# A change to a kernel

A Trainium2 kernel in raw Bass for eight cores. Each change is traced through the code before it is run; then its result is given, and at the end why.

## The inputs

From the reference program:

~~~python
kernel_name = 'mk_adj_preln_d4_adj_r2_ec4d1a'
~~~

The reference program's inputs, by name, type and shape, before any split over the cores:

~~~text
x: float32 [8, 1024, 128]
adj: int32 [8, 1024, 1024]
nodemask: float32 [8, 1024]
L0_gnn_weight: float32 [3, 128, 128]
L0_gnn_w_ih: float32 [384, 128]
L0_gnn_w_hh: float32 [384, 128]
L0_gnn_b_ih: float32 [384]
L0_gnn_b_hh: float32 [384]
L1_gnn_Wq: float32 [128, 128]
L1_gnn_Wk: float32 [128, 128]
L1_gnn_Wv: float32 [128, 128]
L1_gnn_Wo: float32 [128, 128]
L1_gnn_bo: float32 [128]
L2_gnn_W: float32 [128, 128]
L2_gnn_a: float32 [256, 1]
L3_gnn_W: float32 [128, 128]
L3_gnn_a: float32 [256, 1]
~~~

## The kernel

This version passes the check below. Parts that the changes do not touch are left out, as marked.

~~~python
from contextlib import ExitStack
from itertools import zip_longest
import concourse.bass as bass
from concourse import mybir
F32, BF16, F16, I32 = mybir.dt.float32, mybir.dt.bfloat16, mybir.dt.float16, mybir.dt.int32
ACT = mybir.ActivationFunctionType
ALU = mybir.AluOpType
P = 128
G, N, D = 8, 1024, 128
T = N // P
HALF = N // 2
TH = T // 2
LAYERS = 3
HEADS, HD = 8, 16
PAIRS = HEADS // 2
SLOT = 32
Q_BLOCKS = (0, 0, 1, 0, 2, 1)
K_BLOCKS = (0, 1, 0, 2, 0, 1)
ROWS = HD * len(Q_BLOCKS)
PARTS = 3
SLOPE = 0.2
EPS = 1e-5
NO_EDGE = -float(2 ** 100)
LOWEST = -3.0e38
LOW_F2 = -float(2 ** 70)
NEWTON = 3
YBUFS, GBUFS = 8, 4
STEPS = 2 * T
RELUS_AHEAD = 4
TOP_AT = 5
NORM_FIRST = 10
WARM_START, WARM_QKV, WARM_SCORES, WARM_NORM, WARM_HALF, WARM_MAXIMA = 21, 14, 8, 20, 10, 9
WEXT = D + 3
PER_BANK = 3
STAGES = 4
H_SCALE = float(2 ** 12)
PROBS = 16
OW = 132
def build(nc, x, adj, adj_t, nodemask, w0_t, wih_t, whh_t, bih, bhh, wq, wk, wv, wo, wo_last, bo,
          gat_w, gat_wt, gat_a, gat_arep, ident, slot_sum, tile_of_row, out):
    with ExitStack() as ctx:
        def sb(name, shape, dt=F32):
            return ctx.enter_context(nc.sbuf_tensor(name, shape, dt))
        def sem(name):
            return ctx.enter_context(nc.semaphore(name))
        w0t_s = sb("w0t_s", [P, LAYERS, D])
        wih_s = sb("wih_s", [P, 3 * D])
        whh_s = sb("whh_s", [P, 3 * D])
        bih_s = sb("bih_s", [P, 3])
        bhh_s = sb("bhh_s", [P, 3])
        brz_s = sb("brz_s", [P, 3])
        nbz_s = sb("nbz_s", [P, 1])
        wq_s = sb("wq_s", [P, D])
        wk_s = sb("wk_s", [P, D])
        wv_s = sb("wv_s", [P, D])
        wo_s = sb("wo_s", [P, D])
        wo_last_s = sb("wo_last_s", [P, 2, D])
        bo_s = sb("bo_s", [P, D])
        gw_s = sb("gw_s", [P, 2, WEXT])
        ga_s = sb("ga_s", [P, 2, 2])
        warep_s = sb("warep_s", [P, 2, 2, P])
        ident_s = sb("ident_s", [P, P])
        identb_s = sb("identb_s", [P, P], BF16)
        slotsum_s = sb("slotsum_s", [P, P])
        row_tile_s = sb("row_tile_s", [PARTS * TH, TH])
        select_s = sb("select_s", [PARTS * TH, TH, P], BF16)
        alone_col = sb("alone_col", [P, T], BF16)
        alone_row = sb("alone_row", [TH, 2, P], BF16)
        top_parts = sb("top_parts", [P, 2, PARTS * TH], BF16)
        top_row = sb("top_row", [PARTS * TH, 2, P], BF16)
        mask_s = sb("mask_s", [P, T])
        edge01 = sb("edge01", [P, T, N], F16)
        noedge = sb("noedge", [P, T, N], BF16)
        noedge_t = sb("noedge_t", [P, T, N], BF16)
        stage = sb("stage", [P, STAGES, N], I32)
        xs = sb("xs", [P, T, D])
        xn = sb("xn", [P, T, D])
        hT = sb("hT", [P, N])
        stats = sb("stats", [P, T, 6])
        mv = sb("mv", [P, T, 2])
        nt1 = sb("nt1", [P, T]); nt2 = sb("nt2", [P, T]); nt3 = sb("nt3", [P, T])
        seed = sb("seed", [P, T], I32)
        h_parts = sb("h_parts", [P, 2, N], F16)
        work = sb("work", [P, PROBS, HALF])
        q_rows = sb("q_rows", [P, HEADS, N], BF16)
        k_rows = sb("k_rows", [P, HEADS, N], BF16)
        qp = sb("qp", [P, PARTS, N], BF16)
        kp = sb("kp", [P, PARTS, N], BF16)
        vp = sb("vp", [P, T, HEADS, SLOT])
        rowmax = sb("rowmax", [P, PAIRS, 2 * T])
        maxrest = sb("maxrest", [P, 2, 2 * T])
        maxpart = sb("maxpart", [P, 2, PARTS * 2 * T], BF16)
        maxrow = sb("maxrow", [PARTS * 2 * T, 2, P], BF16)
        pvs = sb("pvs", [P, 2, HALF])
        rl = sb("rl", [P, HALF])
        rcp = sb("rcp", [P, 4 * TH])
        ctxn = sb("ctxn", [P, PAIRS, HALF])
        junk = sb("junk", [P, 2, N], BF16)
        wh = sb("wh", [P, T, OW])
        fcol = sb("fcol", [P, T, 3])
        mf2 = sb("mf2", [P, T]); gx = sb("gx", [P, T]); gm = sb("gm", [P, T])
        rinv = sb("rinv", [P, T])
        psum = ctx.enter_context(nc.psum_tensor("banks", [P, 8, HALF], F32))
        halves = (slice(0, HALF), slice(HALF, N))
        quarters = (slice(0, HALF // 2), slice(HALF // 2, HALF))
        def two_banks(k):
            return psum[:, k:k + 2, :].rearrange("p a b -> p (a b)")
        workn = work[:, :, :].rearrange("p (a b) n -> p a (b n)", b=2)
        h_hi, h_lo = (h_parts[:, p, :] for p in range(2))
        garep_s = work[:, 0, :].rearrange("p (k c n) -> p k c n", k=2, c=2)
        gwt_s = work[:, 1, 0:2 * D].rearrange("p (k d) -> p k d", k=2)
        wfold_s = q_rows[:, 0:LAYERS, 0:2 * 3 * D].bitcast(F32)
        result = ctxn[:, 0:2, :].rearrange("p a n -> p (a n)")
        aggT, rT, zT, tT, nT, wT, zhT = (workn[:, k, :] for k in range(1, 8))
        hs = workn[:, 5, :]
        ctx_all = xn[:, :, :].rearrange("p t d -> p (t d)")
        f1row = qp[:, 0:2, :].rearrange("p a n -> p (a n)").bitcast(F32)
        gy, gp = work[:, 0:YBUFS, :], work[:, YBUFS:YBUFS + GBUFS, :]
        gup, gexp = work[:, 12:14, :], work[:, 14:16, :]
        bank_a, bank_b = ((0, 1), (2, 3)), ((2, 3), (0, 1))
        wh_banks = tuple((b[0], b[1], a[0]) for a, b in zip(bank_a, bank_b))
        WH_BANKS = len(wh_banks[0])
        f1_bank, f2_bank = (4, 7), (5, 6)
        last_sums, spread = 7, (4, 5, 6, 7)
        def score_bank(u):
            return (4, 7)[u % 2] if u < T else (4, 7, 5, 6)[u % 4]
        def sums(k, half):
            b = (bank_b, bank_a)[half][k][0]
            return psum[:, b:b + 2, 0:2 * OW].rearrange("p b (t c) -> p b t c", c=OW)
        gru_in, late_in = sem("gru_in"), sem("late_in")
        consts_ready, filled_s, folded, wfold_psum, wfold_ready = (
            sem(n) for n in ("consts_ready", "filled", "folded", "wfold_psum", "wfold_ready"))
        CONSTS, FILLS = 4, 5
        edge_ready = sem("edge_ready")
        x_in, stored = sem("x_in"), sem("stored")
        names = ("chain norm_ready turned hT_ready "
                 "hs_ready hnat_ready hi_ready lo_ready agg_ready aggT_ready hn_ready r_ready "
                 "n_ready z_ready rT_ready zT_ready wT_ready t_ready nT_ready h_ready back_ready "
                 "proj_ready part1_ready rest_ready part2_ready part3_ready rows0_in keys0_in rows_in maxpart_ready maxrow_ready rowmax_done "
                 "slot_ready slot_free v_psum v_ready score_ready prob_ready pv_done pair_saved "
                 "wh_psum wh_ready f2_ready f1_psum f1_ready fcol_saved alone_ready alone_psum alone_saved "
                 "small less_one top_ready top_psum toprow_ready gscore_ready relu_ready arg_ready gprob_ready "
                 "gpv_step gout_ready elu_out result_ready mask_in divided ctx_in rcp_ready spread_ready last_divided wo_ready gfold_ready").split()
        S = {n: sem(n) for n in names}
        stage_in = [sem(f"stage_in{k}") for k in range(STAGES)]
        stage_used = [sem(f"stage_used{k}") for k in range(STAGES)]
        max_in = [sem(f"max_in{hp}") for hp in range(PAIRS)]
        def row_uses(hp):
            return [("row", hp, t, a) for t in range(T) for a in range(2)] + [("max", hp)]
        pair_uses = []
        for hp in range(PAIRS):
            uses = row_uses(hp + 1) if hp + 1 < PAIRS else []
            pair_uses.append(uses + ([("sum", hp - 1)] if hp >= 1 else []))
        slot_order = row_uses(0) + sum(pair_uses, []) + [("sum", PAIRS - 1), ("wo",)]
        slot_at = {u: n for n, u in enumerate(slot_order)}
        def slot_bank(n):
            return 2 * (n % 4) if n < 2 * T else 2 * (n % 2)
        block = ctx.enter_context(nc.Block())
        gru_loads = [(ident_s[:], ident), (wih_s[:], wih_t), (w0t_s[:], w0_t.rearrange("l e d -> e l d")), (whh_s[:], whh_t),
                     (bih_s[:], bih), (bhh_s[:], bhh)]
        late_loads = [(wq_s[:], wq), (wk_s[:], wk), (wv_s[:], wv), (gwt_s, gat_wt), (ga_s[:], gat_a), (garep_s, gat_arep),
                      (wo_s[:], wo), (wo_last_s[:], wo_last), (bo_s[:], bo), (gw_s[:, :, 0:D], gat_w), (slotsum_s[:], slot_sum), (row_tile_s[:], tile_of_row)]
        FIRST_PAIR, OTHER_PAIRS = slice(0, 2), slice(2, HEADS)
        def rows_of(eng, heads, keys, parts, landed):
            blocks, src, dst = ((Q_BLOCKS, qp, q_rows), (K_BLOCKS, kp, k_rows))[keys]
            for part in parts:
                eng.wait_ge(S[("part1_ready", "part2_ready", "part3_ready")[part]], 2 * (keys + 1))
                for n, p in enumerate(blocks):
                    if p == part:
                        eng.dma_start(dst[n * HD:(n + 1) * HD, heads, :], src[HD * heads.start:HD * heads.stop, part, :]
                                      ).then_inc(S[landed], 16)
        @block.sync
        def _(sp):
            sp.dma_start(xs[:, :, :], x.rearrange("(t p) d -> p t d", p=P)).then_inc(x_in, 16)
            for n in range(2 * T):
                k, t = n % STAGES, n % T
                if n == STAGES // 2:
                    sp.wait_ge(gru_in, 16 * len(gru_loads))
                if n >= STAGES:
                    sp.wait_ge(stage_used[k], n // STAGES)
                sp.dma_start(stage[:, k, :], (adj, adj_t)[n // T][t * P:(t + 1) * P, :]).then_inc(stage_in[k], 16)
            sp.dma_start(mask_s[:, :], nodemask).then_inc(S["mask_in"], 16)
            rows_of(sp, FIRST_PAIR, 0, range(PARTS), "rows0_in")
            rows_of(sp, FIRST_PAIR, 1, range(1, PARTS), "rows0_in")
            for keys in range(2):
                rows_of(sp, OTHER_PAIRS, keys, range(PARTS), "rows_in")
            def contexts(hp):
                sp.wait_ge(S["divided"], hp + 1)
                for j in range(4):
                    row = (2 * hp + j // 2) * HD
                    sp.dma_start(ctx_all[row:row + HD, halves[j % 2]], ctxn[SLOT * j:SLOT * j + HD, hp, :]).then_inc(S["ctx_in"], 16)
            for hp in range(PAIRS):
                sp.wait_ge(S["maxrow_ready"], hp + 1)
                for p in range(PARTS):
                    sp.dma_start(q_rows[ROWS + p:ROWS + p + 1, 2 * hp:2 * hp + 2, :],
                                 maxrow[p * 2 * T:(p + 1) * 2 * T, hp % 2, :]).then_inc(max_in[hp], 16)
                if hp >= 2:
                    contexts(hp - 2)
            contexts(PAIRS - 2)
            for h in range(2):
                sp.wait_ge(S["result_ready"], h + 1)
                sp.dma_start(out.rearrange("(t p) d -> p t d", p=P)[:, h * TH:(h + 1) * TH, :],
                             result[:, halves[h]].rearrange("p (t d) -> p t d", t=TH)).then_inc(stored, 16)
            sp.wait_ge(stored, 2 * 16)
        @block.gpsimd
        def _(pool):
            filled = 0
            for dst, value in ((junk[:, 0, 0:HALF], 1.0), (vp[:, :, :, :], 0.0), (vp[:, :, :, HD:HD + 1], 1.0),
                               (k_rows[ROWS:ROWS + SLOT, :, :], -1.0), (wh[:, :, D:OW], 1.0)):
                if filled:
                    pool.wait_ge(filled_s, filled)
                pool.memset(dst, value).then_inc(filled_s, 1)
                filled += 1
            for n in range(T, 2 * T):
                k, t = n % STAGES, n % T
                pool.wait_ge(stage_in[k], 16 * (n // STAGES + 1))
                pool.tensor_scalar(noedge_t[:, t, :], stage[:, k, :], 0.0, NO_EDGE, ALU.is_le, ALU.mult
                                   ).then_inc(stage_used[k], 1)
            rows_of(pool, FIRST_PAIR, 1, (0,), "keys0_in")
            for h in range(2):
                pool.wait_ge(S["norm_ready"], 2 * T + (h + 1) * TH)
                x_h = xs[:, h * TH:(h + 1) * TH, :]
                pool.tensor_scalar(x_h, x_h, 1.0, None, ALU.subtract).then_inc(S["less_one"], 1)
        def stage_tiles_done(eng, upto):
            for k in range(STAGES):
                eng.wait_ge(stage_used[k], (upto - k + STAGES - 1) // STAGES)
        @block.vector
        def _(dve):
            v = nc.vector
            links = [0]
            def link(ins):
                links[0] += 1
                ins.then_inc(S["chain"], 1)
                dve.wait_ge(S["chain"], links[0])
            def chain():
                at = [0]
                def mark(ins):
                    links[0] += 1
                    ins.then_inc(S["chain"], 1)
                    at[0] = links[0]
                def before():
                    dve.wait_ge(S["chain"], at[0])
                return mark, before
            def normalise_steps(h, summed=False):
                ts = range(h * TH, (h + 1) * TH)
                c = slice(h * TH, (h + 1) * TH)
                mark, before = chain()
                if not summed:
                    for t in ts:
                        last = v.bn_stats(stats[:, t, :], xs[:, t, :])
                    mark(last)
                    yield
                    before()
                for t in ts:
                    last = v.bn_aggr(mv[:, t, :], stats[:, t, :])
                mark(last)
                yield
                before()
                mark(v.tensor_scalar(nt1[:, c], mv[:, c, 1], EPS, None, ALU.add))
                yield
                before()
                mark(v.tensor_scalar(seed[:, c], nt1[:, c].bitcast(I32), -0.5, float(0x5F3759DF), ALU.mult, ALU.add))
                y, y_next = seed[:, c].bitcast(F32), nt3[:, c]
                for _ in range(NEWTON):
                    yield
                    before()
                    mark(v.tensor_tensor(nt2[:, c], y, y, ALU.mult))
                    yield
                    before()
                    mark(v.scalar_tensor_tensor(out=nt2[:, c], in0=nt2[:, c], scalar=-0.5, in1=nt1[:, c],
                                                op0=ALU.mult, op1=ALU.mult))
                    yield
                    before()
                    mark(v.scalar_tensor_tensor(out=y_next, in0=nt2[:, c], scalar=1.5, in1=y,
                                                op0=ALU.add, op1=ALU.mult))
                    y, y_next = y_next, y
                yield
                before()
                for t in ts:
                    v.tensor_scalar(xn[:, t, :], xs[:, t, :], mv[:, t, 0:1], y[:, t - h * TH:t - h * TH + 1],
                                    ALU.subtract, ALU.mult).then_inc(S["norm_ready"], 1)
            def normalise(*hs, summed=False):
                for _ in zip_longest(*(normalise_steps(h, summed) for h in hs)):
                    pass
            def flat(tiles, h):
                return tiles[:, h * TH:(h + 1) * TH, :].rearrange("p t d -> p (t d)")
            dve.wait_ge(x_in, 16)
            normalise(0, 1)
            for h in range(2):
                dve.wait_ge(S["norm_ready"], TH * (h + 1))
                v.tensor_scalar(hs[:, halves[h]], flat(xn, h), 0.0, H_SCALE, ALU.max, ALU.mult).then_inc(S["hs_ready"], 1)
            dve.wait_ge(gru_in, 16 * len(gru_loads))
            v.tensor_copy(identb_s[:], ident_s[:]).then_inc(consts_ready, 1)
            v.tensor_tensor(brz_s[:], bih_s[:], bhh_s[:], ALU.add).then_inc(consts_ready, 1)
            dve.wait_ge(consts_ready, 2)
            v.tensor_scalar(nbz_s[:], brz_s[:, 1:2], -1.0, None, ALU.mult).then_inc(consts_ready, 1)
            for t in range(T):
                k = t % STAGES
                dve.wait_ge(stage_in[k], 16 * (t // STAGES + 1))
                v.tensor_scalar(edge01[:, t, :], stage[:, k, :], 0.0, None, ALU.not_equal).then_inc(edge_ready, 1)
                v.tensor_scalar(noedge[:, t, :], stage[:, k, :], 0.0, NO_EDGE, ALU.is_le, ALU.mult).then_inc(stage_used[k], 1)
                if t == 0:
                    for h in range(2):
                        dve.wait_ge(S["hi_ready"], h + 1)
                        v.tensor_tensor(h_lo[:, halves[h]], hs[:, halves[h]], h_hi[:, halves[h]], ALU.subtract
                                        ).then_inc(S["lo_ready"], 1)
            stage_tiles_done(dve, T)
            for l in range(LAYERS):
                for h in range(2):
                    c = halves[h]
                    if l:
                        dve.wait_ge(S["hi_ready"], 2 * l + h + 1)
                        v.scalar_tensor_tensor(out=h_lo[:, c], in0=psum[:, h, :], scalar=H_SCALE, in1=h_hi[:, c],
                                               op0=ALU.mult, op1=ALU.subtract).then_inc(S["lo_ready"], 1)
                for h in range(2):
                    c = halves[h]
                    dve.wait_ge(S["rT_ready"], 2 * l + h + 1)
                    dve.wait_ge(S["hn_ready"], 2 * l + h + 1)
                    link(v.scalar_tensor_tensor(out=tT[:, c], in0=psum[:, h, :], scalar=bhh_s[:, 2:3], in1=rT[:, c],
                                                op0=ALU.add, op1=ALU.mult))
                    dve.wait_ge(S["n_ready"], 2 * l + h + 1)
                    v.tensor_tensor(tT[:, c], psum[:, 2 + h, :], tT[:, c], ALU.add).then_inc(S["t_ready"], 1)
                    dve.wait_ge(S["zT_ready"], 2 * l + h + 1)
                    link(v.tensor_tensor(zhT[:, c], zT[:, c], hT[:, c], ALU.mult))
                    dve.wait_ge(S["nT_ready"], 2 * l + h + 1)
                    dve.wait_ge(S["wT_ready"], 2 * l + h + 1)
                    link(v.tensor_tensor(tT[:, c], nT[:, c], wT[:, c], ALU.mult))
                    v.tensor_tensor(hT[:, c], tT[:, c], zhT[:, c], ALU.add).then_inc(S["h_ready"], 1)
            for h in range(2):
                dve.wait_ge(S["back_ready"], h + 1)
                link(v.tensor_tensor(flat(xs, h), psum[:, h, :], flat(xs, h), ALU.add))
            normalise(0, 1)
            def rest_of(n):
                part, c, scale = (qp, kp)[n // 2], halves[n % 2], (HD ** -0.5, 1.0)[n // 2]
                dve.wait_ge(S["part1_ready"], n + 1)
                v.scalar_tensor_tensor(out=workn[:, n // 2, c], in0=psum[:, n, :], scalar=scale, in1=part[:, 0, c],
                                       op0=ALU.mult, op1=ALU.subtract).then_inc(S["rest_ready"], 1)
            def third_of(n):
                part, c = (qp, kp)[n // 2], halves[n % 2]
                dve.wait_ge(S["part2_ready"], n + 1)
                v.tensor_tensor(part[:, 2, c], workn[:, n // 2, c], part[:, 1, c], ALU.subtract).then_inc(S["part3_ready"], 1)
            for n in range(4):
                rest_of(n)
            for n in range(4):
                third_of(n)
            dve.wait_ge(late_in, 16 * len(late_loads))
            v.tensor_copy(select_s[:], row_tile_s[:, :, None].to_broadcast([PARTS * TH, TH, P])).then_inc(consts_ready, 1)
            def empty(use):
                n, kind = slot_at[use], use[0]
                bank = slot_bank(n)
                dve.wait_ge(S["slot_ready"], n + 1)
                if kind == "row":
                    _, hp, t, a = use
                    if n >= 2:
                        dve.wait_ge(S["slot_free"], n - 1)
                    v.tensor_tensor_reduce(junk[:, n % 2, :], two_banks(bank), noedge[:, t, :], 1.0, LOWEST,
                                           ALU.add, ALU.max, rowmax[:, hp, a * T + t:a * T + t + 1]
                                           ).then_inc(S["slot_free"], 1)
                elif kind == "max":
                    hp = use[1]
                    if hp >= 2:
                        dve.wait_ge(max_in[hp - 2], 16 * PARTS)
                    v.tensor_copy(maxrow[:, hp % 2, :], psum[0:PARTS * 2 * T, bank, :].bitcast(BF16)[:, 0:P]
                                  ).then_inc(S["slot_free"], 1)
                    dve.wait_ge(S["slot_free"], n + 1)
                    dve.sem_inc(S["maxrow_ready"], 1)
                elif kind == "sum":
                    hp = use[1]
                    if hp:
                        dve.wait_ge(S["slot_free"], slot_at[("sum", hp - 1)] + 1)
                    link(v.reciprocal(rl[:], psum[:, bank, :]))
                    v.tensor_tensor(ctxn[:, hp, :], pvs[:, hp % 2, :], rl[:], ALU.mult).then_inc(S["slot_free"], 1)
                    dve.wait_ge(S["slot_free"], n + 1)
                    dve.sem_inc(S["divided"], 1)
            def last_contexts():
                n = slot_at[("sum", PAIRS - 1)]
                hp = PAIRS - 1
                dve.wait_ge(S["slot_ready"], n + 1)
                link(v.reciprocal(rcp[:], psum[:, last_sums, 0:4 * TH]))
                v.tensor_copy(rl[:].rearrange("p (c r) -> p c r", r=SLOT), rcp[:, :, None].to_broadcast([P, 4 * TH, SLOT])
                              ).then_inc(S["rcp_ready"], 1)
                def divide(i):
                    c = slice(i * P, (i + 1) * P)
                    dve.wait_ge(S["spread_ready"], i + 1)
                    v.tensor_tensor(ctxn[:, hp, c], pvs[:, hp % 2, c], psum[:, spread[i], 0:P], ALU.mult).then_inc(S["last_divided"], 1)
                def add(i):
                    dve.wait_ge(S["wo_ready"], i + 1)
                    x_i = xs[:, i:T:TH, :]
                    link(v.tensor_tensor(x_i, psum[:, i, 0:2 * P].rearrange("p (h d) -> p h d", h=2), x_i, ALU.add))
                    for t in (i, i + TH):
                        last = v.bn_stats(stats[:, t, :], xs[:, t, :])
                    return last
                for i in range(TH):
                    divide(i)
                for i in range(TH):
                    last = add(i)
                link(last)
            def cut_maxima(hp):
                c = [maxpart[:, hp % 2, p * 2 * T:(p + 1) * 2 * T] for p in range(PARTS)]
                rest = maxrest[:, hp % 2, :]
                dve.wait_ge(S["slot_free"], slot_at[("row", hp, T - 1, 1)] + 1)
                link(v.tensor_copy(c[0], rowmax[:, hp, :]))
                link(v.tensor_tensor(rest, rowmax[:, hp, :], c[0], ALU.subtract))
                link(v.tensor_copy(c[1], rest))
                v.tensor_tensor(c[2], rest, c[1], ALU.subtract).then_inc(S["maxpart_ready"], 1)
            for use in slot_order[:-2]:
                if use[0] == "max":
                    cut_maxima(use[1])
                empty(use)
            dve.wait_ge(S["slot_free"], slot_at[("row", 0, T - 1, 1)] + 1)
            v.tensor_scalar(alone_col[:], rowmax[:, 0, 0:T], NO_EDGE / 2, NO_EDGE, ALU.is_lt, ALU.mult
                            ).then_inc(S["alone_ready"], 1)
            link(v.tensor_tensor(xs[:, :, :], xs[:, :, :], bo_s[:, None, :].to_broadcast([P, T, D]), ALU.add))
            last_contexts()
            normalise(0, 1, summed=True)
            for k in range(2):
                def row_maxima(t):
                    v.tensor_tensor_reduce(junk[:, t % 2, :], two_banks(f2_bank[0]), noedge[:, t, :], 1.0, LOW_F2,
                                           ALU.add, ALU.max, mf2[:, t:t + 1]).then_inc(S["rowmax_done"], 1)
                def maxima(half):
                    c = slice(half * TH, (half + 1) * TH)
                    part = [top_parts[:, half, p * TH:(p + 1) * TH] for p in range(PARTS)]
                    dve.wait_ge(S["rowmax_done"], k * T + (half + 1) * TH)
                    dve.wait_ge(S["fcol_saved"], WH_BANKS * (k + 1))
                    v.tensor_scalar(gm[:, c], mf2[:, c], SLOPE, None, ALU.mult).then_inc(S["small"], 1)
                    link(v.scalar_tensor_tensor(out=gx[:, c], in0=mf2[:, c], scalar=1.0 - SLOPE, in1=fcol[:, c, 0],
                                                op0=ALU.mult, op1=ALU.add))
                    dve.wait_ge(S["small"], 2 * k + half + 1)
                    link(v.scalar_tensor_tensor(out=gx[:, c], in0=gx[:, c], scalar=0.0, in1=gm[:, c], op0=ALU.max, op1=ALU.add))
                    link(v.tensor_copy(part[0], gx[:, c]))
                    link(v.tensor_tensor(gx[:, c], gx[:, c], part[0], ALU.subtract))
                    link(v.tensor_copy(part[1], gx[:, c]))
                    v.tensor_tensor(part[2], gx[:, c], part[1], ALU.subtract).then_inc(S["top_ready"], 1)
                def exponent(u):
                    dve.wait_ge(S["gscore_ready"], k * STEPS + u + 1)
                    dve.wait_ge(S["relu_ready"], k * STEPS + u + 1)
                    y = gy[:, u % YBUFS, :]
                    v.scalar_tensor_tensor(out=y, in0=psum[:, score_bank(u), :], scalar=fcol[:, u % T, 2:3], in1=y,
                                           op0=ALU.add, op1=ALU.add).then_inc(S["arg_ready"], 1)
                def epilogue_steps(half):
                    c = slice(half * TH, (half + 1) * TH)
                    o = sums(k, half)
                    mark, before = chain()
                    dve.wait_ge(S["gpv_step"], k * STEPS + (half + 1) * T)
                    mark(v.reciprocal(rinv[:, c].rearrange("p (b t) -> p b t", b=2), o[:, :, :, D]))
                    yield
                    before()
                    if k == 0:
                        dve.wait_ge(S["mask_in"], 16)
                        mark(v.tensor_tensor(rinv[:, c], rinv[:, c], mask_s[:, c], ALU.mult))
                        yield
                        before()
                    for b in range(2):
                        last = v.tensor_tensor(gup[:, half, b * 2 * D:(b + 1) * 2 * D].rearrange("p (t d) -> p t d", t=2),
                                               o[:, b, :, 0:D], rinv[:, half * TH + 2 * b:half * TH + 2 * b + 2, None].to_broadcast([P, 2, D]),
                                               ALU.mult)
                    last.then_inc(S["gout_ready"], 1)
                    yield
                    dve.wait_ge(S["gout_ready"], 2 * k + half + 1)
                    x_h = flat(xs, half)
                    if k == 0:
                        dve.wait_ge(S["less_one"], half + 1)
                        mark(v.scalar_tensor_tensor(out=x_h, in0=gup[:, half, :], scalar=0.0, in1=x_h, op0=ALU.max, op1=ALU.add))
                        yield
                        before()
                        dve.wait_ge(S["elu_out"], half + 1)
                        mark(v.scalar_tensor_tensor(out=x_h, in0=gexp[:, half, :], scalar=1.0, in1=x_h, op0=ALU.min, op1=ALU.add))
                        yield
                        before()
                    else:
                        v.scalar_tensor_tensor(out=result[:, halves[half]], in0=gup[:, half, :], scalar=0.0, in1=x_h,
                                               op0=ALU.max, op1=ALU.add).then_inc(S["result_ready"], 1)
                dve.wait_ge(S["f2_ready"], 2 * (k + 1))
                for t in range(TH):
# ... lines 475 to 482 left out
                for u in range(STEPS):
# ... lines 484 to 490 left out
                    elif u == T + 4:
                        for _ in range(3 if k == 0 else 2):
                            next(first_half, None)
                    elif u in (T + 5, T + 6):
                        next(first_half, None)
                for _ in first_half:
                    pass
                next_norm = normalise_steps(0) if k == 0 else iter(())
                for _ in range(NORM_FIRST):
                    next(next_norm, None)
                for _ in zip_longest(next_norm, epilogue_steps(1)):
                    pass
# ... lines 503 to 505 left out
        def _(act):
            a = nc.scalar
            def turn_in(k, banks=(0, 1), hs=(0, 1)):
                for h in hs:
                    act.wait_ge(S["turned"], 2 * k + h + 1)
                    a.activation(hT[:, h * HALF:(h + 1) * HALF], psum[:, banks[h], :], ACT.Relu).then_inc(S["hT_ready"], 1)
            for loads, landed in ((gru_loads, gru_in), (late_loads, late_in)):
                for dst, src in loads:
                    act.dma_start(dst, src).then_inc(landed, 16)
            for h in range(2):
                act.wait_ge(S["hs_ready"], h + 1)
                a.copy(h_hi[:, halves[h]], hs[:, halves[h]]).then_inc(S["hi_ready"], 1)
            turn_in(0)
            act.wait_ge(wfold_psum, 1)
            for l in range(LAYERS):
                a.copy(wfold_s[:, l, :], psum[:, 4 + l, 0:3 * D]).then_inc(wfold_ready, 1)
            act.wait_ge(consts_ready, 3)
            act.wait_ge(filled_s, FILLS)
            for l in range(LAYERS):
                if l:
# ... lines 526 to 548 left out
            def first_of(n):
                act.wait_ge(S["proj_ready"], n + 1)
                a.activation((qp, kp)[n // 2][:, 0, halves[n % 2]], psum[:, n, :], ACT.Copy,
                             scale=(HD ** -0.5, 1.0)[n // 2]).then_inc(S["part1_ready"], 1)
            def second_of(n):
                act.wait_ge(S["rest_ready"], n + 1)
                a.copy((qp, kp)[n // 2][:, 1, halves[n % 2]], workn[:, n // 2, halves[n % 2]]).then_inc(S["part2_ready"], 1)
# ... lines 556 to 559 left out
            act.wait_ge(S["v_psum"], 2)
            a.copy(vp[:, :, :, 0:HD], two_banks(4).rearrange("p (t h d) -> p t h d", t=T, h=HEADS)).then_inc(S["v_ready"], 1)
            for hp in range(PAIRS):
                for u in range(4 * T):
# ... lines 564 to 579 left out
            for k in range(2):
                turn_in(2 + k, bank_a[k], (0, 1) if k == 0 else (1,))
                def projected(b):
                    tiles = slice(b * PER_BANK, min((b + 1) * PER_BANK, T))
                    n = tiles.stop - tiles.start
                    return tiles, psum[:, wh_banks[k][b], 0:n * WEXT].rearrange("p (t c) -> p t c", c=WEXT)
                def columns(b):
                    act.wait_ge(S["wh_psum"], WH_BANKS * k + b + 1)
                    tiles, o = projected(b)
                    a.copy(fcol[:, tiles, :], o[:, :, D:WEXT]).then_inc(S["fcol_saved"], 1)
                def states(b):
                    tiles, o = projected(b)
                    a.copy(wh[:, tiles, 0:D], o[:, :, 0:D]).then_inc(S["wh_ready"], 1)
# ... lines 593 to 595 left out
                def relu(u):
                    if u >= YBUFS:
                        act.wait_ge(S["gprob_ready"], k * STEPS + u - YBUFS + 1)
                    a.activation(gy[:, u % YBUFS, :], f1row[:, halves[u // T]], ACT.Relu, bias=fcol[:, u % T, 1:2]
                                 ).then_inc(S["relu_ready"], 1)
                def top_rows(half):
                    act.wait_ge(S["top_psum"], 2 * k + half + 1)
                    a.copy(top_row[:, half, :], psum[0:PARTS * TH, bank_a[k][1], :].bitcast(BF16)[:, 0:P]
                           ).then_inc(S["toprow_ready"], 1)
# ... lines 605 to 635 left out
        def _(pe):
            mm = nc.tensor.matmul
            def keep_warm(n, bank, source=edge01[:, 0, :]):
                for _ in range(n):
                    mm(psum[:, bank, :], source[:, 0:P], source[:, 0:HALF], start=True, stop=True)
            def turn_out(k, banks=(0, 1), hs=(0, 1)):
                for h in hs:
                    for t in range(TH):
                        pe.wait_ge(S["norm_ready"], k * T + h * TH + t + 1)
                        last = nc.tensor.transpose(psum[:, banks[h], t * P:(t + 1) * P], xn[:, h * TH + t, :], ident_s[:])
                    last.then_inc(S["turned"], 1)
            pe.wait_ge(filled_s, 1)
            keep_warm(WARM_START, 2, junk[:, 0, :])
            pe.wait_ge(gru_in, 16 * len(gru_loads))
            for l in range(LAYERS):
# ... lines 651 to 653 left out
            def tiles_of(h):
                return range(h * TH, (h + 1) * TH)
            def natural(l, h):
                pe.wait_ge(S["h_ready"], 2 * (l - 1) + h + 1)
                for t in range(TH):
                    last = nc.tensor.transpose(psum[:, h, t * P:(t + 1) * P],
                                               hT[:, (h * TH + t) * P:(h * TH + t + 1) * P], ident_s[:])
                return last
            def state_gates(h):
                for gate in range(2):
                    mm(psum[:, 4 + 2 * gate + h, :], whh_s[:, gate * D:(gate + 1) * D], hT[:, halves[h]], start=True, stop=False)
            def aggregate(l, sources, targets):
                for m, ready in ((h_hi, "hi_ready"), (h_lo, "lo_ready")):
                    for s in sources:
                        pe.wait_ge(S[ready], 2 * l + s // TH + 1)
                        if l == 0:
                            pe.wait_ge(edge_ready, s + 1)
                        for h in targets:
                            last = mm(psum[:, 2 + h, :], m[:, s * P:(s + 1) * P], edge01[:, s, halves[h]],
                                      start=(m is h_hi and s == 0), stop=(m is h_lo and s == T - 1))
                return last
            def input_gates(l, h):
                c = halves[h]
                pe.wait_ge(S["lo_ready"], 2 * l + h + 1)
                mm(psum[:, h, :], whh_s[:, 2 * D:3 * D], hT[:, c], start=True, stop=True).then_inc(S["hn_ready"], 1)
                pe.wait_ge(S["aggT_ready"], 2 * l + h + 1)
                mm(psum[:, 4 + h, :], wfold_s[:, l, 0:D], aggT[:, c], start=False, stop=True).then_inc(S["r_ready"], 1)
                mm(psum[:, 2 + h, :], wfold_s[:, l, 2 * D:3 * D], aggT[:, c], start=True, stop=True).then_inc(S["n_ready"], 1)
                mm(psum[:, 6 + h, :], wfold_s[:, l, D:2 * D], aggT[:, c], start=False, stop=True).then_inc(S["z_ready"], 1)
            for l in range(LAYERS):
                if l == 0:
                    pe.wait_ge(wfold_ready, LAYERS)
                    for h in range(2):
                        pe.wait_ge(S["hT_ready"], h + 1)
                        state_gates(h)
                    for s in range(T - 1):
# ... lines 690 to 710 left out
            def slots_free(n):
                before = [m for m in range(n) if slot_bank(m) == slot_bank(n)]
                if before:
                    pe.wait_ge(S["slot_free"], before[-1] + 1)
            def fill(use):
                n, kind = slot_at[use], use[0]
# ... lines 717 to 731 left out
            def project():
                rows = (PAIRS - 1) * 2 * HD
                for use in slot_order[-2:]:
                    slots_free(slot_at[use])
                pe.wait_ge(S["ctx_in"], 16 * 4 * (PAIRS - 1))
                for t in range(T):
                    mm(psum[:, t % TH, t // TH * P:(t // TH + 1) * P], ctx_all[0:rows, t * P:(t + 1) * P], wo_s[0:rows, :],
                       start=(t < TH), stop=False, skip_group_check=True)
# ... lines 740 to 756 left out
            def values():
                for h in range(2):
                    for t in range(TH):
                        last = mm(psum[:, 4 + h, t * P:(t + 1) * P], hT[:, (h * TH + t) * P:(h * TH + t + 1) * P],
                                  wv_s[:], start=True, stop=True)
                    last.then_inc(S["v_psum"], 1)
            def scores(hp, kt, js):
                for j in js:
                    n = 4 * (T * hp + kt) + j
                    if n >= 3:
                        pe.wait_ge(S["prob_ready"], n - 2)
                    mm(psum[:, 4 + n % 3, :], identb_s[:], noedge_t[:, kt, (j % 2) * HALF:(j % 2 + 1) * HALF],
                       start=True, stop=False)
                    mm(psum[:, 4 + n % 3, :], k_rows[0:ROWS + PARTS, 2 * hp + j // 2, kt * P:(kt + 1) * P],
                       q_rows[0:ROWS + PARTS, 2 * hp + j // 2, (j % 2) * HALF:(j % 2 + 1) * HALF],
                       start=False, stop=True).then_inc(S["score_ready"], 1)
            def context(hp, kt):
                n = T * hp + kt
                pe.wait_ge(S["prob_ready"], 4 * n + 4)
                if kt == 0 and hp >= 1:
                    pe.wait_ge(S["pair_saved"], hp)
                for j in range(4):
                    last = mm(psum[SLOT * j:SLOT * (j + 1), 7, :], vp[:, kt, 2 * hp + j // 2, :],
                              work[:, (4 * n + j) % PROBS, :], start=(kt == 0), stop=(kt == T - 1))
                last.then_inc(S["pv_done"], 1)
            for b, w in enumerate((wq_s, wk_s)):
                for h in range(2):
                    if b == 0:
                        pe.wait_ge(S["hT_ready"], 2 + h + 1)
                    mm(psum[:, 2 * b + h, :], w[:], hT[:, h * HALF:(h + 1) * HALF], start=True, stop=True
                       ).then_inc(S["proj_ready"], 1)
            values()
            pe.wait_ge(S["rest_ready"], 4)
            pe.wait_ge(S["v_ready"], 1)
            pe.wait_ge(S["gfold_ready"], 2 * 4)
            pe.wait_ge(consts_ready, CONSTS)
            pe.wait_ge(filled_s, FILLS)
            pe.wait_ge(S["rows0_in"], 16 * (len(Q_BLOCKS) + len(K_BLOCKS) - K_BLOCKS.count(0)))
            pe.wait_ge(S["keys0_in"], 16 * K_BLOCKS.count(0))
# ... lines 796 to 802 left out
                def row():
                    if rows:
                        fill(rows.pop(0))
# ... lines 806 to 833 left out
            for k in range(2):
                a_banks = bank_a[k]
                def less_rows(bank, rows):
                    n = rows.shape[0]
                    for i in range(TH):
                        last = mm(psum[:, bank, i * P:(i + 1) * P], select_s[0:n, i, :], rows,
                                  start=False, stop=True, skip_group_check=True)
                    return last
                def columns_of(f, bank, h):
                    return mm(psum[:, bank, :], warep_s[:, k, f, :], hT[:, halves[h]], start=True, stop=(f == 1), skip_group_check=True)
                def f2_of(h):
                    pe.wait_ge(S["hT_ready"], 2 * (2 + k) + h + 1)
                    columns_of(1, f2_bank[h], h).then_inc(S["f2_ready"], 1)
                def f1_of(h):
                    pe.wait_ge(S["alone_saved"], 1)
                    columns_of(0, f1_bank[h], h)
                    less_rows(f1_bank[h], alone_row[:, h, :]).then_inc(S["f1_psum"], 1)
# ... lines 851 to 885 left out
                def top_rows(half):
                    pe.wait_ge(S["top_ready"], 2 * k + half + 1)
                    nc.tensor.transpose(psum[0:PARTS * TH, a_banks[1], :].bitcast(BF16)[:, 0:P],
                                        top_parts[:, half, :], identb_s[:]).then_inc(S["top_psum"], 1)
# ... lines 890 to 909 left out
def kernel(x, adj, nodemask, L0_gnn_weight, L0_gnn_w_ih, L0_gnn_w_hh, L0_gnn_b_ih, L0_gnn_b_hh,
# ... lines 911 to 914 left out
    def by_row(w):
        heads = w.reshape(D, HEADS, HD).transpose(0, 2, 1)
        return np.concatenate([heads[:, :, :2].reshape(D, 2 * HD), heads[:, :, 2:].reshape(D, D - 2 * HD)], axis=1)
    def last_rows(w):
        o = np.zeros((2, 2, 2, SLOT, D), w.dtype)
        for b in range(2):
            o[b, :, b, :HD] = w.reshape(PAIRS, 2, HD, D)[PAIRS - 1]
        return o.reshape(2, P, D).transpose(1, 0, 2)
    f32 = np.float32
    row = np.arange(P)
    tile_of_row = -(row[:PARTS * TH, None] % TH == row[None, :TH]).astype(f32)
    slot_sum = ((row[:, None] % SLOT == HD) & (row[:, None] // SLOT == row[None, :] // SLOT)).astype(f32)
    x, adj, nodemask = np.asarray(x), np.asarray(adj), np.asarray(nodemask)
    gat_a = [np.asarray(a).reshape(2, D) for a in (L2_gnn_a, L3_gnn_a)]
    arrays = {
# ... lines 930 to 934 left out
        "wv": np.asarray(L1_gnn_Wv), "wo": np.asarray(L1_gnn_Wo), "wo_last": last_rows(np.asarray(L1_gnn_Wo)),
        "bo": np.repeat(np.asarray(L1_gnn_bo)[None, :], P, axis=0),
        "gat_w": np.stack([np.asarray(L2_gnn_W), np.asarray(L3_gnn_W)], axis=1),
        "gat_wt": np.stack([np.asarray(L2_gnn_W).T, np.asarray(L3_gnn_W).T], axis=1),
        "gat_a": np.stack([a.T for a in gat_a], axis=1),
        "gat_arep": np.repeat(np.stack([a.T for a in gat_a], axis=1)[..., None], P, axis=3),
        "ident": np.eye(P, dtype=f32), "slot_sum": slot_sum, "tile_of_row": tile_of_row,
    }
# ... lines 943 to 945 left out
    for name, a in arrays.items():
# ... lines 947 to 949 left out
        args.append(nc.dram_tensor("in_" + name, shape, mybir.dt.from_np(a.dtype), kind="ExternalInput").ap())
    out = nc.dram_tensor("out", (N, D), F32, kind="ExternalOutput").ap()
# ... lines 952 to 955 left out
~~~

## The check

Each version is built for the chip and then run in the instruction-level simulator with its race detector on. The run must end, and the outputs must be finite and agree with the reference within bounds. A version can fail by a data race, a semaphore race, a deadlock, NaN or inf, wrong values, a read of memory that it has not written, or a refusal by the build. The simulator fills memory that was never written with NaN and refuses most reads of bytes that still belong to an earlier tile. The race detector takes semaphore waits and drains, with what follows from them, as order. Queue order serves between TensorE's matmuls and transposes, except in the row-tile case below; on another engine it does not order a compute instruction's write after an earlier compute instruction's read, whatever the distance. It also counts as data races, when nothing orders them, two engines on one PSUM bank and 32-partition quadrant, reads included; two matmuls from different row tiles of one tiling mode into one bank and quadrant; and two Pool instructions in which different Q7 cores both read or both write the same 16 partitions, the cores being counted from each operand's start partition. A wait on an engine's compute instruction covers its earlier compute instructions. Most reads of SBUF or PSUM bytes last written under another tensor's name are refused, padding included.

## Change 1, to the kernel above

~~~diff
--- before.py
+++ after.py
@@ -23,12 +23,11 @@
 NO_EDGE = -float(2 ** 100)
 LOWEST = -3.0e38
 LOW_F2 = -float(2 ** 70)
-NEWTON = 3
 YBUFS, GBUFS = 8, 4
 STEPS = 2 * T
 RELUS_AHEAD = 4
 TOP_AT = 5
-NORM_FIRST = 10
+NORM_FIRST = 2
 WARM_START, WARM_QKV, WARM_SCORES, WARM_NORM, WARM_HALF, WARM_MAXIMA = 21, 14, 8, 20, 10, 9
 WEXT = D + 3
 PER_BANK = 3
@@ -78,8 +77,8 @@
         hT = sb("hT", [P, N])
         stats = sb("stats", [P, T, 6])
         mv = sb("mv", [P, T, 2])
-        nt1 = sb("nt1", [P, T]); nt2 = sb("nt2", [P, T]); nt3 = sb("nt3", [P, T])
-        seed = sb("seed", [P, T], I32)
+        rstd = sb("rstd", [P, T])
+        minus_half = sb("minus_half", [P, T])
         h_parts = sb("h_parts", [P, 2, N], F16)
         work = sb("work", [P, PROBS, HALF])
         q_rows = sb("q_rows", [P, HEADS, N], BF16)
@@ -133,7 +132,7 @@
         CONSTS, FILLS = 4, 5
         edge_ready = sem("edge_ready")
         x_in, stored = sem("x_in"), sem("stored")
-        names = ("chain norm_ready turned hT_ready "
+        names = ("chain var_ready rstd_ready norm_ready turned hT_ready "
                  "hs_ready hnat_ready hi_ready lo_ready agg_ready aggT_ready hn_ready r_ready "
                  "n_ready z_ready rT_ready zT_ready wT_ready t_ready nT_ready h_ready back_ready "
                  "proj_ready part1_ready rest_ready part2_ready part3_ready rows0_in keys0_in rows_in maxpart_ready maxrow_ready rowmax_done "
@@ -204,11 +203,19 @@
             sp.wait_ge(stored, 2 * 16)
         @block.gpsimd
         def _(pool):
-            filled = 0
-            for dst, value in ((junk[:, 0, 0:HALF], 1.0), (vp[:, :, :, :], 0.0), (vp[:, :, :, HD:HD + 1], 1.0),
+            norms = [0]
+            def deviations(*hs):
+                for h in hs:
+                    c = slice(h * TH, (h + 1) * TH)
+                    norms[0] += 1
+                    pool.wait_ge(S["var_ready"], norms[0])
+                    pool.tensor_tensor(rstd[:, c], mv[:, c, 1], minus_half[:, c], ALU.pow).then_inc(S["rstd_ready"], 1)
+            pool.memset(junk[:, 0, 0:HALF], 1.0).then_inc(filled_s, 1)
+            deviations(0, 1)
+            filled = 1
+            for dst, value in ((vp[:, :, :, :], 0.0), (vp[:, :, :, HD:HD + 1], 1.0),
                                (k_rows[ROWS:ROWS + SLOT, :, :], -1.0), (wh[:, :, D:OW], 1.0)):
-                if filled:
-                    pool.wait_ge(filled_s, filled)
+                pool.wait_ge(filled_s, filled)
                 pool.memset(dst, value).then_inc(filled_s, 1)
                 filled += 1
             for n in range(T, 2 * T):
@@ -216,11 +223,14 @@
                 pool.wait_ge(stage_in[k], 16 * (n // STAGES + 1))
                 pool.tensor_scalar(noedge_t[:, t, :], stage[:, k, :], 0.0, NO_EDGE, ALU.is_le, ALU.mult
                                    ).then_inc(stage_used[k], 1)
+            deviations(0, 1)
             rows_of(pool, FIRST_PAIR, 1, (0,), "keys0_in")
+            deviations(0, 1)
             for h in range(2):
                 pool.wait_ge(S["norm_ready"], 2 * T + (h + 1) * TH)
                 x_h = xs[:, h * TH:(h + 1) * TH, :]
                 pool.tensor_scalar(x_h, x_h, 1.0, None, ALU.subtract).then_inc(S["less_one"], 1)
+            deviations(0, 1)
         def stage_tiles_done(eng, upto):
             for k in range(STAGES):
                 eng.wait_ge(stage_used[k], (upto - k + STAGES - 1) // STAGES)
@@ -241,6 +251,7 @@
                 def before():
                     dve.wait_ge(S["chain"], at[0])
                 return mark, before
+            norms = [0]
             def normalise_steps(h, summed=False):
                 ts = range(h * TH, (h + 1) * TH)
                 c = slice(h * TH, (h + 1) * TH)
@@ -253,31 +264,13 @@
                     before()
                 for t in ts:
                     last = v.bn_aggr(mv[:, t, :], stats[:, t, :])
-                mark(last)
+                last.then_inc(S["var_ready"], 1)
+                norms[0] += 1
+                n = norms[0]
                 yield
-                before()
-                mark(v.tensor_scalar(nt1[:, c], mv[:, c, 1], EPS, None, ALU.add))
-                yield
-                before()
-                mark(v.tensor_scalar(seed[:, c], nt1[:, c].bitcast(I32), -0.5, float(0x5F3759DF), ALU.mult, ALU.add))
-                y, y_next = seed[:, c].bitcast(F32), nt3[:, c]
-                for _ in range(NEWTON):
-                    yield
-                    before()
-                    mark(v.tensor_tensor(nt2[:, c], y, y, ALU.mult))
-                    yield
-                    before()
-                    mark(v.scalar_tensor_tensor(out=nt2[:, c], in0=nt2[:, c], scalar=-0.5, in1=nt1[:, c],
-                                                op0=ALU.mult, op1=ALU.mult))
-                    yield
-                    before()
-                    mark(v.scalar_tensor_tensor(out=y_next, in0=nt2[:, c], scalar=1.5, in1=y,
-                                                op0=ALU.add, op1=ALU.mult))
-                    y, y_next = y_next, y
-                yield
-                before()
+                dve.wait_ge(S["rstd_ready"], n)
                 for t in ts:
-                    v.tensor_scalar(xn[:, t, :], xs[:, t, :], mv[:, t, 0:1], y[:, t - h * TH:t - h * TH + 1],
+                    v.tensor_scalar(xn[:, t, :], xs[:, t, :], mv[:, t, 0:1], rstd[:, t:t + 1],
                                     ALU.subtract, ALU.mult).then_inc(S["norm_ready"], 1)
             def normalise(*hs, summed=False):
                 for _ in zip_longest(*(normalise_steps(h, summed) for h in hs)):
~~~

### Trace

1. The diff, hunk by hunk.
   - Constants: `NEWTON` is removed; `NORM_FIRST` goes from 10 to 2.
   - Buffers: `nt1`, `nt2`, `nt3` and `seed` are removed; `rstd` [P, T] and `minus_half` [P, T], both F32, are added.
   - Semaphores: `var_ready` and `rstd_ready` are added.
   - Pool, start: `deviations` is defined; the `junk` memset is pulled out, `deviations(0, 1)` follows, then four fills with an unconditional wait.
   - Pool, later: three more `deviations(0, 1)` calls, after the `noedge_t` tiles, after `rows_of`, and after the `less_one` loop.
   - Vector: `norms` is added, `bn_aggr` signals `var_ready`, the Newton chain goes, and the final subtract and multiply reads `rstd[:, t:t + 1]`.

2. Removed names. `NEWTON`, `nt1`, `nt2`, `nt3` and `seed` are used in the old file only inside `normalise_steps`, whose uses all go. `EPS` was used there as well, in `v.tensor_scalar(nt1[:, c], mv[:, c, 1], EPS, None, ALU.add)`. After the change no printed line reads `EPS`. Two questions follow: where the epsilon enters, and what fills `minus_half`.

3. Who writes `minus_half`? The printed diff shows it in two places: the allocation `minus_half = sb("minus_half", [P, T])`, and the read `pool.tensor_tensor(rstd[:, c], mv[:, c, 1], minus_half[:, c], ALU.pow)`.
   - The pool's memset list in the new version is `junk`, `vp` zeros, `vp` ones, `k_rows`, `wh`: five fills, as `FILLS` = 5 says. None targets `minus_half`.
   - The scalar engine's loads are `gru_loads` and `late_loads`, both printed whole; neither names it.
   - The sync engine's block is printed whole and does not name it.
   - The vector engine before its first normalise has only `dve.wait_ge(x_in, 16)`.
   - Could a left-out line write it? The omitted lines belong to the base version, where the name `minus_half` does not exist, and the diff adds no other line with that name. The omitted lines are therefore closed as a source, since a diff lists every changed line.

   Thus `minus_half` is read without having been written under any name.

4. First trip by hand. Sync loads `xs`, and `x_in` reaches 16. Vector runs `normalise(0, 1)`: generator 0 issues `bn_stats` for t = 0..3 and marks chain 1; generator 1 does t = 4..7 and marks chain 2. Each waits its mark, then issues `bn_aggr`, four per half; the last of each half raises `var_ready` to 1, then 2. Pool, after its `junk` memset, waits `var_ready` >= 1 and issues the pow on c = 0:4, reading `mv[:, 0:4, 1]` and `minus_half[:, 0:4]`. Nothing stands in front of this read that could fill those 16 bytes per partition. The simulator fills such memory with NaN, and the check names a read of memory never written as a failure.

5. Would the build stop it before that? The operand shapes agree: `rstd[:, c]` is [128, 4], `mv[:, c, 1]` is [128, 4] with step 2, and `minus_half[:, c]` is [128, 4]. All are fp32 in SBUF, so the rule that GpSimd cannot reach PSUM is kept. The Trainium skill does not say whether GpSimd takes `pow` as a two-tensor operation. It describes elementwise `tensor_tensor` there as an ordinary C++ loop in fp32. A refusal stays possible but nothing printed supports it. Space shrinks: four [P, 8] 4-byte tensors leave and two arrive.

6. The epsilon. The new expression is var ** -0.5 without `EPS`. If the exponent held -0.5, a variance near 1 would shift by about 5e-6 relative, which is small; a node of zero or very small variance would differ strongly. This is secondary to step 3 because the exponent is never set.

7. Semaphore counts. Calls of `normalise_steps` run 0, 1 | 0, 1 | 0, 1 (summed) | 0, 1 in the first graph layer: `norms` reaches 8. Pool's `deviations(0, 1)` is called four times: 8 as well.
   - In the zipped pairs, generator 0 takes n = 1 and generator 1 takes n = 2 before either waits `rstd_ready`, since each yields after its `bn_aggr`.
   - In the summed call the first step is already `bn_aggr`; n = 5 and 6, same pattern.
   - `var_ready` is raised only by Vector, and `rstd_ready` only by Pool, each in queue order.

   The counts agree.

8. Deadlock. The first `deviations` waits on Vector, which needs only `x_in`, so Pool passes to its fills. The second call comes after the `noedge_t` tiles, which need stage loads; those need Vector's `stage_used` for the first eight tiles, all issued before the second normalise. `rows_of` in the pool waits on `part1_ready` at 4, which follows the second normalise, and `deviations` precedes it. The third follows `rows_of`; the `less_one` loop waits `norm_ready` at 2T + 4 = 20 and then 24, raised by the third normalise, whose `rstd` is requested before that loop. The fourth comes after `less_one`, which the epilogue waits for. With `NORM_FIRST` = 2, `next` twice on the unsummed generator issues `bn_stats` and then `bn_aggr`, stopping before the `rstd_ready` wait. No cycle appears in the printed lines.

9. Ordering of reuse. Pool's write of `rstd` in call n must follow Vector's earlier read of it: Vector's `bn_aggr` of the next call raises `var_ready` after prior instructions, and a wait on an engine's compute instruction covers its earlier compute instructions. Pool's reads of `mv` finish before `rstd_ready`, which Vector waits on before the next `bn_aggr`. Pool's pow after its `junk` memset touches other bytes. No race is seen.

10. Weighing. The read of `minus_half` by the pool's first pow is certain on every schedule, being the first use of the name and one with no writer. It comes before any output exists, so NaN in an output is only what would follow if the read were let through. Next comes the possible refusal of `pow` by the build, and last the lost epsilon. The forecast is a failure on a read of memory never written, met in the first normalisation.

Verdict before the run: it reads memory that it has not written, or goes out of bounds (chance of passing: 3 in 100).

### Result

The version read memory that it had not written, or went out of bounds.

~~~text
RuntimeError: Attempt to read data for sbuf tensor minus_half (id: 42) accessed memory that's uninitialized
~~~

## Trying a fix

Steps 3 and 4 found it: minus_half, id 42 in the message, has no writer before the first pow. A repair must fill it with -0.5 and make Pool wait, without changing FILLS. Step 6's dropped EPS is restored too, on Vector, before var_ready.

~~~diff
--- before.py
+++ after.py
@@ -28,5 +28,5 @@
 RELUS_AHEAD = 4
 TOP_AT = 5
-NORM_FIRST = 2
+NORM_FIRST = 3
 WARM_START, WARM_QKV, WARM_SCORES, WARM_NORM, WARM_HALF, WARM_MAXIMA = 21, 14, 8, 20, 10, 9
 WEXT = D + 3
@@ -211,5 +211,7 @@
                     pool.wait_ge(S["var_ready"], norms[0])
                     pool.tensor_tensor(rstd[:, c], mv[:, c, 1], minus_half[:, c], ALU.pow).then_inc(S["rstd_ready"], 1)
+            pool.memset(minus_half[:, :], -0.5)
             pool.memset(junk[:, 0, 0:HALF], 1.0).then_inc(filled_s, 1)
+            pool.wait_ge(filled_s, 1)
             deviations(0, 1)
             filled = 1
@@ -265,5 +267,8 @@
                 for t in ts:
                     last = v.bn_aggr(mv[:, t, :], stats[:, t, :])
-                last.then_inc(S["var_ready"], 1)
+                mark(last)
+                yield
+                before()
+                v.tensor_scalar(mv[:, c, 1], mv[:, c, 1], EPS, None, ALU.add).then_inc(S["var_ready"], 1)
                 norms[0] += 1
                 n = norms[0]
~~~

The wait for filled_s at 1 covers the junk memset and the minus_half memset before it, so every pow reads -0.5; filled_s still ends at 5. The EPS add waits for its bn_aggr, and NORM_FIRST = 3 stops after that add and before the rstd_ready wait. No tensor is added. What remains is a fault that the first one hid, such as Pool's pow or an ordering once held by the Newton chain; a pass is likely. Chance of passing: 87 in 100.

The patched version passed the check.

The pass confirms that the memset, the wait and the added steps work together; no hunk was run alone, and the patched version was not run on a chip. It cures the fault and keeps the pow on Pool. "A repair must fill it with -0.5 and make Pool wait, without changing FILLS" is too strong: a counted memset would serve too, if `FILLS`, the starting value of `filled` and the waits on `filled_s` at 1 were adjusted to match. The restored `EPS` adds one chained Vector instruction per half in each normalisation.

## Why change 1 failed

The deciding rule, that memory must be written before it is read, comes from the check. Before the change no buffer held the exponent: the Newton chain took its constants as immediates, such as `scalar=-0.5` and `scalar=1.5`, and read only `mv`, from `bn_aggr`, and scratch that it had written itself.

A chip would be harmed: by the code, the exponent would be whatever those bytes held, and every normalised row depends on it. Not run.

The trace in hindsight. The forecast was right. Step 3 decided it by going through the writers of `minus_half`; step 4 placed the first read correctly in the first pow. The recount agrees as far as the print goes: seven printed passes of `normalise_steps`, the eighth likely falling in left-out lines, against four calls of `deviations(0, 1)` with two passes each, and five increments of `filled_s` for `FILLS` = 5, which the patched version keeps.

Step 5 left open whether the build accepts `pow` on Pool; the patched version keeps that operation there, so the check accepts it, which settles nothing about a chip. The dropped epsilon of step 6 was a real second defect; the patched version removes it with `v.tensor_scalar(mv[:, c, 1], mv[:, c, 1], EPS, None, ALU.add)`. No run shows its effect alone. Steps 7 to 9 rest partly on left-out vector lines.

To carry over. When a change replaces computed scratch by a new constant operand, find the line that fills that buffer and the wait that orders the fill before the first read. When it removes the only use of a constant such as `EPS`, find where that term enters now.
